# A change to a kernel

A Trainium2 kernel in raw Bass. Each change is traced through the code before it is run; then its result is given, and at the end why.

## The inputs

The reference program's inputs, by name, type and shape:

~~~text
x: float32 [1, 1024, 128]
ctx_768: float32 [1, 6404, 96]
L0_xattn_Wq: float32 [128, 128]
L0_xattn_bq: float32 [128]
L0_xattn_Wk: float32 [96, 128]
L0_xattn_bk: float32 [128]
L0_xattn_Wv: float32 [96, 128]
L0_xattn_bv: float32 [128]
L0_ffn_Wg: float32 [8, 128]
L0_ffn_ln_scale: float32 [8, 128]
L0_ffn_ln_bias: float32 [8, 128]
L0_ffn_W1: float32 [8, 128, 32]
L0_ffn_b1: float32 [8, 32]
L0_ffn_W2: float32 [8, 32, 128]
L0_ffn_b2: float32 [8, 128]
L1_xattn_Wq: float32 [128, 512]
L1_xattn_Wk: float32 [96, 512]
L1_xattn_Wv: float32 [96, 512]
L1_xattn_Wo: float32 [512, 128]
L1_xattn_bo: float32 [128]
L1_ffn_gw: float32 [128, 32]
L1_ffn_gb: float32 [32]
L1_ffn_w1: float32 [32, 128, 64]
L1_ffn_b1: float32 [32, 64]
L1_ffn_w3: float32 [32, 128, 64]
L1_ffn_b3: float32 [32, 64]
L1_ffn_w2: float32 [32, 64, 128]
L1_ffn_b2: float32 [32, 128]
L1_ffn_sw1: float32 [128, 128]
L1_ffn_sb1: float32 [128]
L1_ffn_sw3: float32 [128, 128]
L1_ffn_sb3: float32 [128]
L1_ffn_sw2: float32 [128, 128]
L1_ffn_sb2: float32 [128]
~~~

## The kernel

This version passes the check below. Parts that the changes do not touch are left out, as marked.

~~~python
from contextlib import ExitStack
import concourse.bass as bass
from concourse import mybir
F32 = mybir.dt.float32
F32R = mybir.dt.float32r
BF16 = mybir.dt.bfloat16
U32 = mybir.dt.uint32
ALU = mybir.AluOpType
ACT = mybir.ActivationFunctionType
AX = mybir.AxisListType.X
P = 128
TOK = 1024
TT = TOK // P
HALF = TOK // 2
D = 128
KEYS = 6404
CD = 96
KT = 126
TILES = 51
CH = 3
CHUNKS = TILES // CH
CK = CH * KT
PADDED = TILES * KT
PAD_AT = KEYS - (TILES - 1) * KT
HEADS = 8
HD = 64
# ... lines 27 to 29 left out
E1, H1 = 32, 64
G1 = E1 * H1 // P
GROUPS, TOPK = 8, 4
EPS = 1e-5
PAD_SCORE = -1e30
PAIR_W = 3 * P + 2
BANKS_S = 5
B_KEYS = 2
PAIRS = ((3, 4), (5, 6))
B_MAX = 3
B_AUX, B_ACC = 5, 7
FIRST_PAIRS, FIRST_KP = ((0, 1), (2, 3), (6, 7)), 4
EARLY = (3, 6, 9)
B_LOGITS, B_HIDDEN, B_SPREAD, B_MASK = 0, (1, 2, 3, 6), (5, 1, 2, 3), (7, 0)
GT = 4
GROUPS_H = -(-TILES // GT)
RING = 16
AHEAD = RING - 1
STEPS = TT // 2
PROBS = 2 * GT
LAST_ROWS = KEYS - (TILES - 1) * KT
def group_tiles(c):
    return min(GT, TILES - c * GT)
def rows_of(t):
    return LAST_ROWS if t == TILES - 1 else KT
def block_tiles(b):
    return range(b * GT, b * GT + group_tiles(b))
def projected_in(h, b):
    group = GROUPS_H * h + b + AHEAD
    return group if group < GROUPS_H * HEADS else None
def group_parts(g):
    n = group_tiles(g % GROUPS_H)
    return (0, slice(0, 2)), (1, slice(2, n))
def score_bank(t, half):
    return (2 * (t % GT) + half) % BANKS_S
def adds_to(h, t):
    return TILES * h + max(t, 1)
def key_bank(g):
    return FIRST_KP + g % 2 if g < EARLY[0] else FIRST_KP
def steps_in(h, b):
    group = GROUPS_H * h + b + AHEAD - 1
    if group >= GROUPS_H * HEADS:
        return [], [], []
    steps = [group * STEPS + i for i in range(STEPS)]
    middle = [GROUPS_H * STEPS + b] if h == 0 and b < STEPS else []
    return steps[:2], middle, steps[2:]
def by_vector(h, t):
    return h == HEADS - 1 or t % GT == GT - 1
def vector_done(h, t):
    before = h * (TILES // GT)
    return before + (max(t, 1) if h == HEADS - 1 else (t + 1) // GT)
def vector_adds(h, t):
    before = h * (TILES // GT)
    return before + (max(t, 1) if h == HEADS - 1 else t // GT + 1)
def build_program(nc, x, ctx_rows, ctx_t, a_wq, a_bq, a_wkt, a_bk, a_wv, a_bv,
# ... lines 85 to 88 left out
    with ExitStack() as ctx:
        def sb(name, shape, dt=F32):
            return ctx.enter_context(nc.sbuf_tensor(name, shape, dt))
        def sem(name):
            return ctx.enter_context(nc.semaphore(name))
        def sems(name, n):
            return [sem(f"{name}{i}") for i in range(n)]
        v_dram = nc.dram_tensor("v_scratch", [TILES, KT, HEADS * HD], F32, kind="Internal").ap()
        ps = ctx.enter_context(nc.psum_tensor("ps", [P, 8, HALF], F32))
        ident = sb("ident", [P, P])
        neg_ident = sb("neg_ident", [P, P])
        ones = sb("ones", [P, P])
        iota = sb("iota", [P, E1])
# ... lines 102 to 128 left out
        in_x, in_a, in_wv, in_f0, in_c, in_f1 = (sem(f"in_{n}") for n in ("x", "a", "wv", "f0", "c", "f1"))
# ... lines 130 to 146 left out
        PE_BIAS, PE_LOGITS, PE_HIDDEN, PE_MASK, PE_SPREAD, PE_OUT = 1, 2, (3, 4, 6, 7), 5, 8, 12
# ... lines 148 to 159 left out
        g_step, g_logits, g_exp, g_cw, g_cwt, g_cwtsb, g_spread_ready, g_store = (
            sem(f"g_{n}") for n in ("step", "logits", "exp", "cw", "cwt", "cwtsb", "spread_ready", "store"))
        g_xs, g_whi, g_wlo = sem("g_xs"), sem("g_whi"), sem("g_wlo")
        g_w13 = sems("g_w13", 2)
        g_w, g_u, g_silu, g_h, g_gate, g_hg, g_y, g_fin = (
            sems(f"g_{n}", 2) for n in ("w", "u", "silu", "h", "gate", "hg", "y", "fin"))
        top8 = sb("top8", [P, TT, 8])
        idx8 = sb("idx8", [P, TT, 8], U32)
        idxf8 = sb("idxf8", [P, TT, 8])
        mask_t = v_mem[0:E0, 5 * TOK:6 * TOK]
        hid0 = v_mem[:, 3 * TOK:5 * TOK].rearrange("p (g t) -> p g t", g=G0)
        used = [0]
        def over_ctx(*shape):
            n, at = 1, used[0]
            for m in shape:
                n *= m
            used[0] += n
            flat = ctx_mem[:, at:at + n]
            return flat.rearrange("p (a b) -> p a b", a=shape[0]) if len(shape) == 2 else flat
        gl, gp, cw = over_ctx(TT, E1), over_ctx(TT, E1), over_ctx(TT, E1)
        gm, gs = over_ctx(TT), over_ctx(TT)
        pmax, pmin, qmax, qmin, keep = (over_ctx(TT, GROUPS) for _ in range(5))
        cw_t, cw_r = over_ctx(TOK)[0:E1, :], over_ctx(TOK)[0:E1, :]
        x3_t, ranks = over_ctx(TOK), over_ctx(TT * TOPK * E1)
        pair_w = sb("pair_w", [P, 2, PAIR_W])
        with ExitStack() as first:
            def sb_a(name, shape, dt=F32):
                return first.enter_context(nc.sbuf_tensor(name, shape, dt))
            keys_hl = sb_a("keys_hl", [P, TILES, 2, KT], F32R)
            kslot = sb_a("kslot", [P, CH, 2, KT], F32R)
# ... lines 190 to 221 left out
        with ExitStack() as second:
            def sb_b(name, shape, dt=F32):
                return second.enter_context(nc.sbuf_tensor(name, shape, dt))
# ... lines 225 to 230 left out
        psums_v = xn[0:KT, :, :].rearrange("p t d -> p (t d)").rearrange("p (a b) -> p a b", a=2)
        k_full = probs[HD:P, 0:2, 0:GT * KT].rearrange("p b (n k) -> p b n k", k=KT)
        with ExitStack() as third:
            def sb_c(name, shape, dt=F32):
                return third.enter_context(nc.sbuf_tensor(name, shape, dt))
            parts = sb_c("parts", [P, 2 * TOK + 8 * P], F32R)
            cw_b = sb_c("cw_b", [E1, TOK], BF16)
            cw_3 = sb_c("cw_3", [3 * E1, TOK], BF16)
            silu = sb_c("silu", [P, 2, HALF])
            hgate = sb_c("hgate", [P, 2, HALF])
            gw = sb_c("gw", [P, E1])
            gb = sb_c("gb", [P, E1])
            b2_1 = sb_c("b2_1", [E1, D])
            sb2 = sb_c("sb2", [P, 1])
            spread1 = sb_c("spread1", [3 * E1, G1, P], BF16)
        x_hi, x_lo = parts[:, 0:TOK], parts[:, TOK:2 * TOK]
        w_parts = parts[:, 2 * TOK:2 * TOK + 8 * P].rearrange("p (s a c) -> p s a c", s=2, a=2)
        block = ctx.enter_context(nc.Block())
        crow_v = ctx_rows.rearrange("(n p) c -> n p c", p=KT)
        v_dram_v = v_dram.rearrange("n p (h d) -> h p n d", h=HEADS)
        def f32(ap):
            return ap.bitcast(F32)
        def halves(ap):
            return ap.rearrange("p (a b) -> p a b", a=2)
        def cols(half):
            return slice(half * HALF, (half + 1) * HALF)
        def context_lo(eng, q):
            part = slice(q * CHUNKS, (q + 1) * CHUNKS)
            eng.wait_ge(a_chi, q + 1)
            eng.tensor_tensor(keys_hl[0:CD, part, 1, :], ctx_f.rearrange("p (n k) -> p n k", k=KT)[:, part, :],
                              f32(keys_hl[0:CD, part, 0, :]), ALU.subtract).then_inc(a_clo, 1)
        def flat(ap):
            return ap.rearrange("p a b -> p (a b)")
        def tile_cols(t):
            return slice(t * P, (t + 1) * P)
        @block.sync
        def _(sp):
            sp.dma_start(x_tok[:, :, :], x.rearrange("(t p) d -> p t d", p=P)).then_inc(in_x, 16)
            sp.dma_start(ident[:, :], ident_in).then_inc(in_id, 16)
            for dst, src in ((wq0[:, :], a_wq), (bq0[:, :], a_bq), (wkt0[:, 0:CD], a_wkt), (wkt0[:, CD:CD + 1], a_bk),
                             (wv0[0:CD, 0:D], a_wv), (wv0[CD:CD + 1, 0:D], a_bv)):
                sp.dma_start(dst, src).then_inc(in_a, 16)
            for q in range(CH):
                part = slice(q * CHUNKS * KT, (q + 1) * CHUNKS * KT)
                sp.dma_start(ctx_f[:, part], ctx_t[:, part]).then_inc(in_ctx[q], 16)
            sp.dma_start(wv1_f, c_wv_in).then_inc(in_wv, 16)
            for dst, src in ((w1_in, f0_w1), (sc0, f0_scale), (bi0, f0_bias), (wgt, f0_wgt), (b1_0, f0_b1),
# ... lines 278 to 297 left out
            with sp.Fori(0, CHUNKS - 1) as g:
                k1 = sp.snap(g + 1)
                for j in range(CH):
                    sp.wait_ge(a_lo[j], k1)
                    sp.dma_start(vslot[:, j, 0:CD],
                                 crow_v[bass.ds(g * CH + CH + j, 1)].rearrange("a p c -> p (a c)")).then_inc(a_cslot[j], 16)
            for j in range(CH):
                sp.wait_ge(a_vout[j], 16 * CHUNKS)
# ... lines 306 to 311 left out
                sp.wait_ge(c_kp, GROUPS_H * (h - 1))
                sp.dma_start(wk1[:, h % 2, :], c_wk_in[h]).then_inc(c_wk[h % 2], 16)
                sp.wait_ge(c_attended, TILES * (h - 1))
                sp.dma_start(v_tiles[:, h % 2], v_dram_v[h]).then_inc(c_vload[h % 2], 16)
            sp.wait_ge(c_scored, 2 * TILES * HEADS)
            for dst, src in ((gw[:, :], f1_gw), (gb[:, :], f1_gb), (b2_1[:, :], f1_b2),
                             (sb2[:, :], f1_sb2), (spread1[:, :, :], spread1_in)):
                sp.dma_start(dst, src).then_inc(in_f1, 16)
            def load_up(m, split, s):
                sp.wait_ge(g_wlo, split)
                sp.dma_start(pair_w[:, s, 0:2 * P],
                             f1_pairs[bass.ds(m, 1), :, 0:2 * P].rearrange("a p c -> p (a c)")).then_inc(g_w13[s], 16)
            def load_down(m, used, s):
                for half in range(2):
                    sp.wait_ge(g_y[half], used)
                sp.dma_start(pair_w[:, s, 2 * P:PAIR_W],
                             f1_pairs[bass.ds(m, 1), :, 2 * P:PAIR_W].rearrange("a p c -> p (a c)")).then_inc(g_w[s], 16)
            for s in range(2):
                load_up(2 + s, 1 + s, s)
# ... lines 331 to 338 left out
            for half in range(2):
                sp.wait_ge(g_fin[half], 1)
                sp.dma_start(out_t[:, cols(half)], x3_t[:, cols(half)]).then_inc(g_store, 16)
            sp.wait_ge(g_store, 32)
        @block.gpsimd
        def _(pool):
# ... lines 345 to 368 left out
            with pool.Fori(0, CHUNKS) as g:
                vkeys = pool.snap(g + (CHUNKS + 1))
                k1 = pool.snap(g + 1)
                for j in range(CH):
                    pool.wait_ge(a_vkeys[j], vkeys)
                    pool.wait_ge(a_lo[(j - 1) % CH], k1 if j else g)
                    pool.tensor_tensor(rows_lo[:, j, :], vslot[:, j, 0:CD + 1], f32(rows_hi[:, j, :]),
                                       ALU.subtract).then_inc(a_lo[j], 1)
            pool.wait_ge(attended[CH - 1], CHUNKS)
            pool.memset(f32(q_low[0:HD, :, :]), 0.0).then_inc(q_zero, 1)
            for g in range(AHEAD):
# ... lines 380 to 382 left out
                if g == EARLY[-1]:
                    pool.wait_ge(ln_out, 3 * TT)
                    pool.wait_ge(in_c, 48)
                    pool.tensor_tensor(x_tok[:, :, :], x_tok[:, :, :], bo1[:, :].unsqueeze(1).to_broadcast([P, TT, D]),
                                       ALU.add).then_inc(c_bo, 1)
                    pool.wait_ge(c_bo, 1)
                if g == AHEAD - 1:
# ... lines 390 to 398 left out
                pool.tensor_tensor(ring[HD:P, g, 0:n, 1, :], k_full[:, g % 2, 0:n, :], f32(ring[HD:P, g, 0:n, 0, :]),
                                   ALU.subtract).then_inc(c_klo_first, 1)
            for h in range(HEADS):
                sums = psums[:, h % 2, :]
# ... lines 403 to 421 left out
            def w_lo(m1, s):
                pool.wait_ge(g_whi, m1)
                pool.tensor_tensor(w_parts[:, s, 1, :], pair_w[:, s, 0:2 * P], f32(w_parts[:, s, 0, :]),
                                   ALU.subtract).then_inc(g_wlo, 1)
# ... lines 426 to 432 left out
        def _(act):
            def std_of(n, twice=False):
                act.wait_ge(ln_var, n + 1)
                if twice:
                    act.activation(std[:, :], mean_var[:, :, 1], ACT.Sqrt, bias=eps2_col[:, :],
                                   scale=1.0 + EPS).then_inc(ln_std, 1)
                else:
                    act.activation(std[:, :], mean_var[:, :, 1], ACT.Sqrt, bias=eps_col[:, :]).then_inc(ln_std, 1)
            def turned(n, dst):
                act.wait_ge(tr_psum, 2 * n + 1)
                act.copy(dst[:, 0:HALF], ps[:, 6, :]).then_inc(tr_act, 1)
# ... lines 444 to 457 left out
            def v_keys(n, j):
                act.copy(kslot[0:CD, j, :, :].rearrange("p a k -> p (a k)"),
                         f32(keys_hl[0:CD, bass.ds(n, 1), :, :]).rearrange("p n a k -> p (n a k)")
                         ).then_inc(a_vkeys[j], 1)
            def v_evac(j, k1, sixteen_k):
                act.wait_ge(a_vproj[j], k1)
                act.wait_ge(a_vout[j], sixteen_k)
                act.copy(v_stage[:, j, :], ps[0:KT, 4 + j, :]).then_inc(a_vevac[j], 1)
# ... lines 466 to 478 left out
            def exp0(jj, kv, kp):
                act.wait_ge(a_padd[jj], kp)
                act.wait_ge(a_plo0[jj], kp)
                for half in range(2):
                    u = 2 * jj + half
                    act.wait_ge(scored[u], kv)
                    act.activation(probs0[:, jj, cols(half)], ps[0:KT, u, :], ACT.Exp, scale=float(D) ** -0.5)
            def exp0_hi(jj, kv, kp):
                for half in range(2):
                    u = 2 * jj + half
                    act.wait_ge((a_av0, attended)[half][(jj - 1) % CH], kv if jj else kp)
                    act.activation(p_hi[:, cols(half)], ps[0:KT, u, :], ACT.Exp,
                                   scale=float(D) ** -0.5).then_inc(exped[u], 1)
            def exp_tiles(k, k1, k2):
                exp0(1, k1, k)
                exp0_hi(0, k1, k)
                exp0(2, k1, k)
                exp0_hi(1, k1, k)
                if k2 is not None:
                    exp0(0, k2, k1)
                exp0_hi(2, k1, k)
# ... lines 500 to 505 left out
            def k_first(g):
                n = group_tiles(g % GROUPS_H)
                act.wait_ge(c_kp, g + 1)
                act.copy(ring[:, g, 0:n, 0, :],
                         ps[:, key_bank(g), 0:n * KT].rearrange("p (n k) -> p n k", k=KT)).then_inc(c_khi, 1)
                if g >= 2:
                    act.wait_ge(c_klo_first, g - 1)
                act.copy(k_full[:, g % 2, 0:n, :],
                         ps[HD:P, key_bank(g), 0:n * KT].rearrange("p (n k) -> p n k", k=KT)).then_inc(c_kfull, 1)
# ... lines 515 to 538 left out
            def q_hi(h, half, bank):
                act.wait_ge(c_qproj, 2 * h + half + 1)
                act.copy(q_heads[:, h % 3, cols(half)], ps[:, bank, :]).then_inc(c_qhi, 1)
            def q_rows(h):
                act.wait_ge(c_qhi, 2 * h + 2)
                if h >= 3:
                    act.wait_ge(c_scored, 2 * TILES * (h - 2))
                act.copy(q_low[HD:P, h % 3, :], f32(q_heads[0:HD, h % 3, :])).then_inc(c_qlow, 1)
            def k_hi_parts(g, bank):
                act.wait_ge(c_kp, g + 1)
                for part, tiles in group_parts(g):
                    for half in range(2):
                        ins = act.copy(ring[half * HD:(half + 1) * HD, g % RING, tiles, 0, :],
                                       ps[part * HD:(part + 1) * HD, bank, 0:(tiles.stop - tiles.start) * KT]
                                       .rearrange("p (n k) -> p n k", k=KT))
                ins.then_inc(c_khi, 1)
            def acc_out(h):
                act.wait_ge(c_attended, TILES * (h + 1))
                if h:
                    act.wait_ge(c_out, 2 * h)
                act.copy(acc_raw[:, :], ps[:, B_ACC, :]).then_inc(c_acc, 1)
            for half in range(2):
                q_hi(0, half, FIRST_PAIRS[2][half])
# ... lines 562 to 598 left out
            def w_hi(s, loads, last_up):
                act.wait_ge(g_w13[s], loads)
                if last_up is not None:
                    act.wait_ge(g_u[1], last_up)
                act.copy(w_parts[:, s, 0, :], pair_w[:, s, 0:2 * P]).then_inc(g_whi, 1)
            act.wait_ge(tr_act, 4)
            act.wait_ge(tr_dve, 4)
            act.copy(x_hi, xn_t[:, :]).then_inc(g_xs, 1)
            for s in range(2):
                w_hi(s, 16, None)
            act.wait_ge(g_exp, 1)
            act.activation(gp, gp, ACT.Exp).then_inc(g_exp, 1)
            turned(4, x3_t)
            def act_item(m, s, half, m1, loads):
                if half == 0:
                    act.wait_ge(g_w[s], loads)
                act.wait_ge(g_u[half], m1)
                if not (isinstance(m, int) and m == 0):
                    act.wait_ge(g_h[half], m)
                act.activation(silu[:, half, :], ps[:, half, :], ACT.Silu,
                               bias=pair_w[:, s, 3 * P:3 * P + 1]).then_inc(g_silu[half], 1)
            for half in range(2):
                act_item(0, 0, half, 1, 16)
            w_hi(0, 32, 1)
            act.wait_ge(g_cwt, 1)
            act.copy(halves(cw_t), ps[0:E1, 4:6, :]).then_inc(g_cwtsb, 1)
            def act_pairs(i, last):
                m = [act.snap(2 * i + n) for n in (1, 2, 3)]
                loads = [act.snap(16 * i + n) for n in (16, 32, 48)]
                for n in range(2):
                    for half in range(2):
                        act_item(m[n], 1 - n, half, m[n + 1], loads[n])
                    if not last:
                        w_hi(1 - n, loads[n + 1], m[n + 1])
# ... lines 633 to 636 left out
        def _(dve):
            def layernorm(n, src, dst):
# ... lines 639 to 648 left out
                for t in range(TT):
                    dve.tensor_scalar(dst[:, t, :], src[:, t, :], mean_var[:, t, 0:1], rstd[:, t:t + 1],
                                      ALU.subtract, ALU.mult).then_inc(ln_out, 1)
            def turned(n, dst):
                dve.wait_ge(tr_psum, 2 * n + 2)
                dve.tensor_copy(dst[:, HALF:TOK], ps[:, 7, :]).then_inc(tr_dve, 1)
# ... lines 655 to 660 left out
            dve.wait_ge(a_q, 2)
            dve.tensor_scalar(halves(q0_t), ps[:, 3:5, :], bq0[:, :], None, ALU.add).then_inc(a_qsb, 1)
            context_lo(dve, 1)
            dve.wait_ge(a_qhi, 1)
            dve.tensor_tensor(halves(q_all[0:CD, :]), ps[0:CD, 6:8, :], halves(f32(q_max[0:CD, :])),
                              ALU.subtract).then_inc(a_qlo, 1)
            dve.wait_ge(a_wvs, 1)
            dve.tensor_tensor(wv1_lo[0:CD, :], wv1_f, f32(wv1_hi[0:CD, :]), ALU.subtract).then_inc(a_wvs, 1)
            dve.wait_ge(in_id, 16)
            dve.tensor_scalar(neg_ident[:, :], ident[:, :], -1.0, None, ALU.mult).then_inc(neg_ready, 1)
            for g in range(CHUNKS):
                for i in range(TT):
# ... lines 673 to 675 left out
            dve.wait_ge(max_reduced, TT * CHUNKS)
            dve.tensor_reduce(row_max[:, :], chunk_max0[:, :, :], AX, ALU.max).then_inc(max_found, 1)
            def fill0(n, j):
                dve.tensor_copy(kslot[0:CD + 1, j, :, :].rearrange("p a k -> p (a k)"),
                                f32(keys_hl[0:CD + 1, bass.ds(n, 1), :, :]).rearrange("p n a k -> p (n a k)")
                                ).then_inc(slot_keys[j], 1)
# ... lines 682 to 690 left out
            dve.tensor_tensor(halves(q_shift[CD:CD + 1, :]), ps[CD:CD + 1, 3:5, :], halves(f32(q_max[CD:CD + 1, :])),
                              ALU.add).then_inc(shifted, 1)
            def context_rows_hi(j, k, k16):
                dve.wait_ge(a_cslot[j], k16)
                dve.wait_ge(attended[j], k)
                dve.tensor_copy(rows_hi[:, j, :], vslot[:, j, 0:CD + 1]).then_inc(a_vkeys[j], 1)
            def probs_lo(j, k1):
                for half in range(2):
                    dve.wait_ge(exped[2 * j + half], k1)
                    dve.tensor_tensor(p_lo[:, cols(half)], probs0[:, j, cols(half)], f32(p_hi[:, cols(half)]),
                                      ALU.subtract).then_inc((a_plo0, a_padd)[half][j], 1)
            with dve.Fori(0, CHUNKS - 1) as g:
                k1 = dve.snap(g + 1)
# ... lines 704 to 768 left out
            def q_lo(h, half, bank):
                dve.wait_ge(c_qhi, 2 * h + half + 1)
                q = q_heads[HD:P, h % 3, cols(half)]
                dve.tensor_tensor(q, ps[HD:P, bank, :], f32(q), ALU.subtract).then_inc(c_qlo, 1)
            def k_lo(g, bank):
                dve.wait_ge(c_khi, g + 1)
                for part, tiles in group_parts(g):
                    rows = slice(part * HD, (part + 1) * HD)
                    ins = dve.tensor_tensor(ring[HD:P, g % RING, tiles, 1, :],
                                            ps[rows, bank, 0:(tiles.stop - tiles.start) * KT]
                                            .rearrange("p (n k) -> p n k", k=KT),
                                            f32(ring[rows, g % RING, tiles, 0, :]), ALU.subtract)
                ins.then_inc(c_klo, 1)
            def maxima(step, count, banks):
                g, i = step // STEPS, 2 * (step % STEPS)
                h, c = divmod(g, GROUPS_H)
                dve.wait_ge(c_max, 2 * count + 2)
                dve.tensor_reduce(chunk_max[:, h % 2, i:i + 2, c], ps[:, banks[0]:banks[1] + 1, 0:group_tiles(c) * KT], AX,
                                  ALU.max).then_inc(c_reduced, 1)
            def row_maxima(h, count):
                dve.wait_ge(c_reduced, count)
                dve.tensor_reduce(row_max[:, :], chunk_max[:, h % 2, :, :], AX, ALU.max).then_inc(c_found, 1)
            def shift(h):
                dve.wait_ge(c_row, h + 1)
                for half in range(2):
                    tiles = TT // 2
                    dve.tensor_tensor(q_low[0:TT, h % 3, cols(half)].rearrange("p (t c) -> p t c", c=P),
                                      ps[0:TT, B_AUX, 0:P].unsqueeze(1).to_broadcast([TT, tiles, P]),
                                      diag[:, half * tiles:(half + 1) * tiles].unsqueeze(2).to_broadcast([TT, tiles, P]),
                                      ALU.mult).then_inc(c_shift, 1)
            def reciprocals(h):
                dve.wait_ge(c_sums, h + 1)
                if h:
                    dve.wait_ge(c_x, 2 * h)
                dve.reciprocal(rden[:, :], ps[:, B_AUX, 0:TT]).then_inc(c_rden, 1)
            def add_output(h, part, banks):
                dve.wait_ge(c_out, 2 * h + part + 1)
                dve.wait_ge(c_rden, h + 1)
                if h == 0 and part == 0:
                    dve.wait_ge(c_bo, 1)
                for u in (2 * part, 2 * part + 1):
                    for half in range(2):
                        t = half * (TT // 2) + u
                        ins = dve.scalar_tensor_tensor(out=x_tok[:, t, :], in0=ps[:, banks[half], tile_cols(u % 2)],
                                                       scalar=rden[:, t:t + 1], in1=x_tok[:, t, :],
                                                       op0=ALU.mult, op1=ALU.add)
                ins.then_inc(c_x, 1)
# ... lines 816 to 823 left out
            def add_rows(h, t):
# ... lines 825 to 828 left out
                if t > first:
                    dve.wait_ge(c_sumd, vector_adds(h, t) - 1)
                    dve.tensor_tensor(sums[0:r, :], sums[0:r, :], new[0:r, :], ALU.add).then_inc(c_sumd, 1)
                    return
                if h >= 2:
# ... lines 834 to 836 left out
                else:
                    dve.tensor_tensor(sums, probs[0:KT, (n - 1) % PROBS, HALF:TOK], new, ALU.add).then_inc(c_sumd, 1)
            count = GROUPS_H * STEPS
            for h in range(HEADS):
# ... lines 841 to 879 left out
            steps = [0]
            def link(ins):
                steps[0] += 1
                ins.then_inc(g_step, 1)
                dve.wait_ge(g_step, steps[0])
            dve.wait_ge(g_logits, 1)
            logits = ps[:, 0, 0:TT * E1].rearrange("p (t e) -> p t e", e=E1)
            def over(col, *shape):
                return col.unsqueeze(len(shape)).to_broadcast([P, *shape])
            dve.wait_ge(in_f1, 16 * 5)
            link(dve.tensor_tensor(gl, logits, gb[:, :].unsqueeze(1).to_broadcast([P, TT, E1]), ALU.add))
            link(dve.tensor_reduce(gm, gl, AX, ALU.max))
            dve.tensor_tensor(gp, gl, over(gm, TT, E1), ALU.subtract).then_inc(g_exp, 1)
            turned(4, x3_t)
            dve.wait_ge(g_exp, 2)
            link(dve.tensor_reduce(gs, gp, AX, ALU.add))
# ... lines 896 to 901 left out
            link(dve.tensor_tensor(qmin, members[:, :, :, 2], members[:, :, :, 3], ALU.min))
            link(dve.tensor_tensor(pmin, pmin, qmin, ALU.max))
            link(dve.tensor_tensor(qmin, pmax, qmax, ALU.min))
            link(dve.tensor_tensor(pmax, pmax, qmax, ALU.max))
            link(dve.tensor_tensor(pmin, pmin, qmin, ALU.max))
            link(dve.tensor_tensor(pmax, pmax, pmin, ALU.add))
            def first_four(values, width, chosen):
                for t in range(TT):
                    ins = dve.max(top8[:, t, :], values[:, t, :])
                link(ins)
                for t in range(TT):
                    ins = dve.max_index(idx8[:, t, :], top8[:, t, :], values[:, t, :])
                link(ins)
                link(dve.tensor_copy(idxf8[:, :, :], idx8[:, :, :]))
                hits = ranks[:, 0:TT * TOPK * width].rearrange("p (t r e) -> p t r e", t=TT, r=TOPK)
                link(dve.tensor_tensor(hits, iota[:, 0:width].unsqueeze(1).unsqueeze(1).to_broadcast([P, TT, TOPK, width]),
                                       idxf8[:, :, 0:TOPK].unsqueeze(3).to_broadcast([P, TT, TOPK, width]), ALU.is_equal))
                link(dve.tensor_reduce(chosen, hits.rearrange("p t r e -> p t e r"), AX, ALU.add))
            def gated(m, s, half, m1, shared=False):
                dve.wait_ge(g_silu[half], m1)
                if not shared:
                    dve.wait_ge(g_y[half], m)
                ins = dve.scalar_tensor_tensor(out=hgate[:, half, :], in0=ps[:, 2 + half, :],
                                               scalar=pair_w[:, s, 3 * P + 1:3 * P + 2], in1=silu[:, half, :],
                                               op0=ALU.add, op1=ALU.mult)
                ins.then_inc(g_h[half], 1)
                if not shared:
                    dve.wait_ge(g_h[half], m1)
                    dve.wait_ge(g_gate[half], m)
                    dve.tensor_tensor(hgate[:, half, :], ps[:, 4 + half, :], hgate[:, half, :],
                                      ALU.mult).then_inc(g_hg[half], 1)
            first_four(pmax, GROUPS, keep)
            for half in range(2):
                gated(0, 0, half, 1, shared=True)
            link(dve.tensor_scalar(keep, keep, 2.0, -2.0, ALU.mult, ALU.add))
            link(dve.tensor_tensor(gp.rearrange("p t (g m) -> p t g m", m=E1 // GROUPS), members,
                                   over(keep, TT, GROUPS, E1 // GROUPS), ALU.add))
            first_four(gp, E1, cw)
            dve.tensor_tensor(cw, cw, gl, ALU.mult).then_inc(g_cw, 1)
            dve.wait_ge(g_cwtsb, 1)
            link(dve.tensor_copy(cw_3[0:E1, :], cw_t))
            link(dve.tensor_tensor(cw_r, cw_t, cw_3[0:E1, :], ALU.subtract))
            link(dve.tensor_copy(cw_b[:, :], cw_r))
            link(dve.tensor_copy(cw_3[E1:2 * E1, :], cw_b[:, :]))
            link(dve.tensor_tensor(cw_r, cw_r, cw_b[:, :], ALU.subtract))
            dve.tensor_copy(cw_3[2 * E1:3 * E1, :], cw_r).then_inc(g_spread_ready, 1)
            with dve.Fori(0, G1 // 2) as i:
                m = [dve.snap(2 * i + n) for n in (1, 2, 3)]
                for n in range(2):
                    for half in range(2):
                        gated(m[n], 1 - n, half, m[n + 1])
            for half in range(2):
                dve.wait_ge(g_y[half], G1 + 1)
                dve.scalar_tensor_tensor(out=x3_t[:, cols(half)], in0=ps[:, 6 + half, :], scalar=sb2[:, :],
                                         in1=x3_t[:, cols(half)], op0=ALU.add, op1=ALU.add).then_inc(g_fin[half], 1)
        @block.tensor
        def _(pe):
            def turn(n, src, layernorm=None):
                for t in range(TT):
                    if layernorm is not None:
                        pe.wait_ge(ln_out, layernorm * TT + t + 1)
                    ins = pe.transpose(ps[:, 6 + t // 4, tile_cols(t % 4)], src[:, t, :], ident[:, :])
                    if t % 4 == 3:
                        ins.then_inc(tr_psum, 1)
            def turned(n):
                pe.wait_ge(tr_act, n + 1)
                pe.wait_ge(tr_dve, n + 1)
# ... lines 969 to 980 left out
            for g in range(CHUNKS):
                for i in range(TT):
# ... lines 983 to 986 left out
                    if i in (2, 4, 6):
# ... lines 988 to 997 left out
                        pe.matmul(v, kslot[0:CD, j, 0, :], wv1_lo[0:CD, :], start=False, stop=False)
                        pe.matmul(v, kslot[0:CD, j, 1, :], wv1_hi[0:CD, :], start=False, stop=True).then_inc(a_vproj[j], 1)
            pe.wait_ge(max_found, 1)
            pe.wait_ge(neg_ready, 1)
# ... lines 1002 to 1006 left out
            def scores0(jj, kv, kp):
                pe.wait_ge(slot_keys[jj], kv)
                for half in range(2):
                    u = 2 * jj + half
                    pe.wait_ge(exped[u], kp)
                    s = ps[0:KT, u, :]
                    pe.matmul(s, kslot[0:CD + 1, jj, 0, :], q_shift[0:CD + 1, cols(half)], start=True, stop=False)
                    pe.matmul(s, kslot[0:CD, jj, 0, :], q_all[0:CD, cols(half)], start=False, stop=False)
                    pe.matmul(s, kslot[0:CD + 1, jj, 1, :], q_pad[0:CD + 1, cols(half)], start=False,
                              stop=True).then_inc(scored[u], 1)
            def attend0(j, k1):
                pe.wait_ge(a_lo[j], k1)
                for half in range(2):
                    o = ps[0:CD + 1, 6 + half, :]
                    pe.wait_ge((a_plo0, a_padd)[half][j], k1)
                    pe.matmul(o, rows_hi[:, j, :], p_hi[:, cols(half)], start=False, stop=False, skip_group_check=True)
                    pe.matmul(o, rows_lo[:, j, :], p_hi[:, cols(half)], start=False, stop=False, skip_group_check=True)
                    pe.matmul(o, rows_hi[:, j, :], p_lo[:, cols(half)], start=False, stop=False,
                              skip_group_check=True).then_inc((a_av0, attended)[half][j], 1)
# ... lines 1026 to 1029 left out
            def chunk0(k, k1, k2):
                scores0(2, k1, k)
                attend0(0, k1)
                if k2 is not None:
                    scores0(0, k2, k1)
                attend0(1, k1)
                if k2 is not None:
                    scores0(1, k2, k1)
                attend0(2, k1)
# ... lines 1039 to 1075 left out
            def hidden(n):
                g, half = n // 2, n % 2
                pe.matmul(ps[:, B_HIDDEN[n], :], w1s[:, tile_cols(g)], xn_t[:, cols(half)], start=True, stop=True).then_inc(f_pe, 1)
# ... lines 1079 to 1094 left out
            def out(t):
                return ps[:, B_MASK[t // 4], tile_cols(t % 4)]
# ... lines 1097 to 1110 left out
            def q_proj(h, half, bank):
                if half == 0:
                    pe.wait_ge(c_wq[h % 2], 16 * (h // 2 + 1))
                pe.matmul(ps[:, bank, :], wq1[:, h % 2, :], xn_t[:, cols(half)], start=True, stop=True).then_inc(c_qproj, 1)
            def k_proj_parts(g, bank):
                h, c = divmod(g, GROUPS_H)
                if c == 0:
                    pe.wait_ge(c_wk[h % 2], 16 * (h // 2 + 1))
                for part, tiles in group_parts(g):
                    at, width = (c * GT + tiles.start) * KT, (tiles.stop - tiles.start) * KT
                    ins = pe.matmul(ps[part * HD:(part + 1) * HD, bank, 0:width], wk1[:, h % 2, 0:HD],
                                    ctx_f[:, at:at + width], start=True, stop=True)
                ins.then_inc(c_kp, 1)
            def max_scores(step, banks):
                g, i = step // STEPS, 2 * (step % STEPS)
                h, c = divmod(g, GROUPS_H)
                pe.wait_ge(c_khi, g + 1)
                pe.wait_ge(c_qhi, 2 * h + 2)
                pe.wait_ge(c_qlow, h + 1)
                for half, q in enumerate((q_heads, q_low)):
                    rows = slice(half * HD, (half + 1) * HD)
                    pe.matmul(ps[:, banks[half], 0:group_tiles(c) * KT], q[rows, h % 3, tile_cols(i + half)],
                              ring[rows, g % RING, 0:group_tiles(c), 0, :], start=True, stop=True).then_inc(c_max, 1)
            def row_shift(h):
                pe.wait_ge(c_found, h + 1)
                pe.matmul(ps[0:TT, B_AUX, 0:P], row_max[:, :], neg_ident[:, :], start=True, stop=True).then_inc(c_row, 1)
# ... lines 1137 to 1177 left out
            def sum_rows(h):
                pe.wait_ge(c_sum, adds_to(h, TILES - 1 if h == HEADS - 1 else TILES))
                pe.wait_ge(c_sumd, vector_done(h, TILES - 1))
                for t in range(TT):
                    rows = psums[:, h % 2, tile_cols(t)]
                    if h == HEADS - 1 and t >= TT // 2:
                        rows = psums_v[:, h % 2, tile_cols(t - TT // 2)]
                    ins = pe.matmul(ps[:, B_AUX, t:t + 1], rows, ones[0:KT, 0:1], start=True, stop=True)
                ins.then_inc(c_sums, 1)
            def project_out(h, part, banks):
                if part == 0:
                    pe.wait_ge(c_acc, h + 1)
                    pe.wait_ge(c_rden, h + 1)
                for u in (2 * part, 2 * part + 1):
                    for half in range(2):
                        rows = slice(half * HD, (half + 1) * HD)
                        ins = pe.matmul(ps[:, banks[half], tile_cols(u % 2)], acc_raw[rows, tile_cols(u)], wo1[rows, h, :],
                                        start=True, stop=True)
                ins.then_inc(c_out, 1)
# ... lines 1197 to 1270 left out
            pe.wait_ge(c_x, 2 * HEADS - 2)
            sum_rows(HEADS - 1)
            for part in range(2):
                project_out(HEADS - 1, part, PAIRS[part])
            turn(3, xn, 3)
            turned(3)
            pe.wait_ge(in_f1, 16 * 5)
            for t in range(TT):
                o = ps[:, 0, t * E1:(t + 1) * E1]
                ins = pe.matmul(o, xn_t[:, tile_cols(t)], gw[:, :], start=True, stop=True)
            ins.then_inc(g_logits, 1)
            turn(4, x_tok)
            def up(m, s, half, m1, shared=False):
                pe.wait_ge(g_wlo, m1)
                if not shared:
                    pe.wait_ge(g_h[half], m)
                for w in range(2):
                    o = ps[:, 2 * w + half, :]
                    hi, lo = w_parts[:, s, 0, tile_cols(w)], w_parts[:, s, 1, tile_cols(w)]
                    pe.matmul(o, hi, x_hi[:, cols(half)], start=True, stop=False)
                    pe.matmul(o, hi, x_lo[:, cols(half)], start=False, stop=False)
                    ins = pe.matmul(o, lo, x_hi[:, cols(half)], start=False, stop=True)
                ins.then_inc(g_u[half], 1)
            def gate(pair, half):
                pe.wait_ge(g_hg[half], pair)
                pe.matmul(ps[:, 4 + half, :], spread1[:, bass.ds(pair, 1), :].rearrange("p a c -> p (a c)"),
                          cw_3[:, cols(half)], start=True, stop=True).then_inc(g_gate[half], 1)
            def down(s, half, ready, count, start=False, stop=False):
                pe.wait_ge(ready[half], count)
                pe.matmul(ps[:, 6 + half, :], pair_w[:, s, 2 * P:3 * P], hgate[:, half, :], start=start, stop=stop,
                          skip_group_check=True).then_inc(g_y[half], 1)
            pe.wait_ge(g_step, 1)
            pe.wait_ge(g_xs, 2)
            for half in range(2):
                up(0, 0, half, 1, shared=True)
            turned(4)
            for half in range(2):
                down(0, half, g_h, 1, start=True)
            up(1, 1, 0, 2)
            pe.wait_ge(g_cw, 1)
            for t in range(TT):
                ins = pe.transpose(ps[0:E1, 4 + t // 4, tile_cols(t % 4)], cw[:, t, :], ident[:, :])
            ins.then_inc(g_cwt, 1)
            pe.wait_ge(g_cwtsb, 1)
            for half in range(2):
                pe.matmul(ps[:, 6 + half, :], b2_1[:, :], cw_t[:, cols(half)], start=False, stop=False, skip_group_check=True)
            pe.wait_ge(g_spread_ready, 1)
            gate(0, 0)
            def two_pairs(i, last):
                m1, m2 = pe.snap(2 * i + 1), pe.snap(2 * i + 2)
                m3 = pe.snap(2 * i + 3)
                up(m1, 1, 1, m2)
                gate(m1 - 1, 1)
                down(1, 0, g_hg, m1)
                up(m2, 0, 0, m3)
                gate(m1, 0)
                down(1, 1, g_hg, m1)
                up(m2, 0, 1, m3)
                gate(m1, 1)
                down(0, 0, g_hg, m2, stop=last)
                if not last:
                    up(m3, 1, 0, pe.snap(2 * i + 4))
                    gate(m2, 0)
                down(0, 1, g_hg, m2, stop=last)
            with pe.Fori(0, G1 // 2 - 1) as i:
                two_pairs(i, False)
            two_pairs(G1 // 2 - 1, True)
def kernel(**inputs):
    import numpy as np
    import concourse.bacc as bacc
    import ml_dtypes
    from concourse.bass_utils import run_bass_kernel_spmd
    a = {n: np.asarray(v) for n, v in inputs.items()}
    c = np.ascontiguousarray
    context = a["ctx_768"][0]
    context = np.concatenate([context, context[KEYS - (PADDED - KEYS):]], 0)
    w1, w3, w2 = a["L1_ffn_w1"], a["L1_ffn_w3"], a["L1_ffn_w2"]
# ... lines 1348 to 1353 left out
    wq = a["L1_xattn_Wq"].reshape(D, HEADS, HD).transpose(1, 0, 2)
    wk = a["L1_xattn_Wk"].reshape(CD, HEADS, HD).transpose(1, 0, 2)
    wo = a["L1_xattn_Wo"].reshape(HEADS, HD, D).transpose(1, 0, 2)
    spread0 = np.zeros((E0, G0, P), np.float32)
    for e in range(E0):
        spread0[e, e // EG0, (e % EG0) * H0:(e % EG0 + 1) * H0] = 1.0
    spread1 = np.zeros((3 * E1, G1, P), ml_dtypes.bfloat16)
    for e in range(E1):
        for part in range(3):
            spread1[part * E1 + e, e // 2, (e % 2) * H1:(e % 2 + 1) * H1] = 1.0
    arrays = {
        "x": a["x"][0],
        "ctx_rows": context,
        "ctx_t": context.T,
        "a_wq": a["L0_xattn_Wq"],
        "a_bq": a["L0_xattn_bq"].reshape(D, 1),
# ... lines 1370 to 1384 left out
        "c_bo": np.tile(a["L1_xattn_bo"], (P, 1)),
        "f1_gw": a["L1_ffn_gw"],
        "f1_gb": np.tile(a["L1_ffn_gb"], (P, 1)),
        "f1_pairs": np.stack(pairs[-1:] + pairs[:-1]),
        "f1_b2": a["L1_ffn_b2"],
        "f1_sb2": a["L1_ffn_sb2"].reshape(D, 1),
        "ident": np.eye(P, dtype=np.float32),
        "iota": np.tile(np.arange(E1, dtype=np.float32), (P, 1)),
        "spread0": spread0,
        "spread1": spread1,
    }
    arrays = {f"in_{n}": c(v) for n, v in arrays.items()}
    nc = bacc.Bacc("TRN2", target_bir_lowering=False, num_devices=1)
    args = [nc.dram_tensor(n, v.shape, mybir.dt.from_np(v.dtype), kind="ExternalInput").ap() for n, v in arrays.items()]
    out_t = nc.dram_tensor("out_t", [D, TOK], F32, kind="ExternalOutput").ap()
    build_program(nc, *args, out_t)
# ... lines 1401 to 1403 left out
~~~

## The check

Each version is built for the chip and then run in the instruction-level simulator with its race detector on. The run must end, and the outputs must be finite and agree with the reference within bounds. A version can fail by a data race, a semaphore race, a deadlock, NaN or inf, wrong values, a read of memory that it has not written, or a refusal by the build. The simulator fills memory that was never written with NaN and refuses most reads of bytes that still belong to an earlier tile.

## Change 1, to the kernel above

~~~diff
--- before.py
+++ after.py
@@ -3,7 +3,6 @@
 from concourse import mybir
 F32 = mybir.dt.float32
 F32R = mybir.dt.float32r
-BF16 = mybir.dt.bfloat16
 U32 = mybir.dt.uint32
 ALU = mybir.AluOpType
 ACT = mybir.ActivationFunctionType
@@ -33,6 +32,7 @@
 EPS = 1e-5
 PAD_SCORE = -1e30
 PAIR_W = 3 * P + 2
+MARK, UNUSED = 9.0, -9.0
 BANKS_S = 5
 B_KEYS = 2
 PAIRS = ((3, 4), (5, 6))
@@ -179,8 +179,8 @@
         gl, gp, cw = over_ctx(TT, E1), over_ctx(TT, E1), over_ctx(TT, E1)
         gm, gs = over_ctx(TT), over_ctx(TT)
         pmax, pmin, qmax, qmin, keep = (over_ctx(TT, GROUPS) for _ in range(5))
-        cw_t, cw_r = over_ctx(TOK)[0:E1, :], over_ctx(TOK)[0:E1, :]
-        x3_t, ranks = over_ctx(TOK), over_ctx(TT * TOPK * E1)
+        cw_t = over_ctx(TOK)[0:E1, :]
+        x3_t = over_ctx(TOK)
         pair_w = sb("pair_w", [P, 2, PAIR_W])
         with ExitStack() as first:
             def sb_a(name, shape, dt=F32):
@@ -234,15 +234,15 @@
             def sb_c(name, shape, dt=F32):
                 return third.enter_context(nc.sbuf_tensor(name, shape, dt))
             parts = sb_c("parts", [P, 2 * TOK + 8 * P], F32R)
-            cw_b = sb_c("cw_b", [E1, TOK], BF16)
-            cw_3 = sb_c("cw_3", [3 * E1, TOK], BF16)
+            cw_parts = sb_c("cw_parts", [2 * E1, TOK], F32R)
+            spread1 = sb_c("spread1", [2 * E1, G1, P], F32R)
             silu = sb_c("silu", [P, 2, HALF])
             hgate = sb_c("hgate", [P, 2, HALF])
+            spread_raw = sb_c("spread_raw", [2 * E1, G1 * P])
             gw = sb_c("gw", [P, E1])
             gb = sb_c("gb", [P, E1])
             b2_1 = sb_c("b2_1", [E1, D])
             sb2 = sb_c("sb2", [P, 1])
-            spread1 = sb_c("spread1", [3 * E1, G1, P], BF16)
         x_hi, x_lo = parts[:, 0:TOK], parts[:, TOK:2 * TOK]
         w_parts = parts[:, 2 * TOK:2 * TOK + 8 * P].rearrange("p (s a c) -> p s a c", s=2, a=2)
         block = ctx.enter_context(nc.Block())
@@ -315,7 +315,7 @@
                 sp.dma_start(v_tiles[:, h % 2], v_dram_v[h]).then_inc(c_vload[h % 2], 16)
             sp.wait_ge(c_scored, 2 * TILES * HEADS)
             for dst, src in ((gw[:, :], f1_gw), (gb[:, :], f1_gb), (b2_1[:, :], f1_b2),
-                             (sb2[:, :], f1_sb2), (spread1[:, :, :], spread1_in)):
+                             (sb2[:, :], f1_sb2), (spread_raw[0:E1, :], spread1_in), (spread_raw[E1:2 * E1, :], spread1_in)):
                 sp.dma_start(dst, src).then_inc(in_f1, 16)
             def load_up(m, split, s):
                 sp.wait_ge(g_wlo, split)
@@ -606,6 +606,8 @@
             act.copy(x_hi, xn_t[:, :]).then_inc(g_xs, 1)
             for s in range(2):
                 w_hi(s, 16, None)
+            act.wait_ge(in_f1, 16 * 6)
+            act.copy(spread1[:, :, :].rearrange("p a c -> p (a c)"), spread_raw[:, :])
             act.wait_ge(g_exp, 1)
             act.activation(gp, gp, ACT.Exp).then_inc(g_exp, 1)
             turned(4, x3_t)
@@ -621,6 +623,7 @@
                 act_item(0, 0, half, 1, 16)
             w_hi(0, 32, 1)
             act.wait_ge(g_cwt, 1)
+            act.copy(halves(cw_parts[0:E1, :]), ps[0:E1, 4:6, :]).then_inc(g_cwtsb, 1)
             act.copy(halves(cw_t), ps[0:E1, 4:6, :]).then_inc(g_cwtsb, 1)
             def act_pairs(i, last):
                 m = [act.snap(2 * i + n) for n in (1, 2, 3)]
@@ -886,7 +889,7 @@
             logits = ps[:, 0, 0:TT * E1].rearrange("p (t e) -> p t e", e=E1)
             def over(col, *shape):
                 return col.unsqueeze(len(shape)).to_broadcast([P, *shape])
-            dve.wait_ge(in_f1, 16 * 5)
+            dve.wait_ge(in_f1, 16 * 6)
             link(dve.tensor_tensor(gl, logits, gb[:, :].unsqueeze(1).to_broadcast([P, TT, E1]), ALU.add))
             link(dve.tensor_reduce(gm, gl, AX, ALU.max))
             dve.tensor_tensor(gp, gl, over(gm, TT, E1), ALU.subtract).then_inc(g_exp, 1)
@@ -905,18 +908,14 @@
             link(dve.tensor_tensor(pmax, pmax, qmax, ALU.max))
             link(dve.tensor_tensor(pmin, pmin, qmin, ALU.max))
             link(dve.tensor_tensor(pmax, pmax, pmin, ALU.add))
-            def first_four(values, width, chosen):
+            def first_four(values, width, marked):
                 for t in range(TT):
                     ins = dve.max(top8[:, t, :], values[:, t, :])
                 link(ins)
+                link(dve.memset(top8[:, :, TOPK:8], UNUSED))
                 for t in range(TT):
-                    ins = dve.max_index(idx8[:, t, :], top8[:, t, :], values[:, t, :])
+                    ins = dve.match_replace(marked[:, t, :], top8[:, t, :], values[:, t, :], MARK)
                 link(ins)
-                link(dve.tensor_copy(idxf8[:, :, :], idx8[:, :, :]))
-                hits = ranks[:, 0:TT * TOPK * width].rearrange("p (t r e) -> p t r e", t=TT, r=TOPK)
-                link(dve.tensor_tensor(hits, iota[:, 0:width].unsqueeze(1).unsqueeze(1).to_broadcast([P, TT, TOPK, width]),
-                                       idxf8[:, :, 0:TOPK].unsqueeze(3).to_broadcast([P, TT, TOPK, width]), ALU.is_equal))
-                link(dve.tensor_reduce(chosen, hits.rearrange("p t r e -> p t e r"), AX, ALU.add))
             def gated(m, s, half, m1, shared=False):
                 dve.wait_ge(g_silu[half], m1)
                 if not shared:
@@ -933,18 +932,14 @@
             first_four(pmax, GROUPS, keep)
             for half in range(2):
                 gated(0, 0, half, 1, shared=True)
-            link(dve.tensor_scalar(keep, keep, 2.0, -2.0, ALU.mult, ALU.add))
+            link(dve.tensor_scalar(keep, keep, MARK, 2.0, ALU.not_equal, ALU.mult))
             link(dve.tensor_tensor(gp.rearrange("p t (g m) -> p t g m", m=E1 // GROUPS), members,
-                                   over(keep, TT, GROUPS, E1 // GROUPS), ALU.add))
+                                   over(keep, TT, GROUPS, E1 // GROUPS), ALU.subtract))
             first_four(gp, E1, cw)
-            dve.tensor_tensor(cw, cw, gl, ALU.mult).then_inc(g_cw, 1)
+            dve.scalar_tensor_tensor(out=cw, in0=cw, scalar=MARK, in1=gl, op0=ALU.is_equal, op1=ALU.mult).then_inc(g_cw, 1)
             dve.wait_ge(g_cwtsb, 1)
-            link(dve.tensor_copy(cw_3[0:E1, :], cw_t))
-            link(dve.tensor_tensor(cw_r, cw_t, cw_3[0:E1, :], ALU.subtract))
-            link(dve.tensor_copy(cw_b[:, :], cw_r))
-            link(dve.tensor_copy(cw_3[E1:2 * E1, :], cw_b[:, :]))
-            link(dve.tensor_tensor(cw_r, cw_r, cw_b[:, :], ALU.subtract))
-            dve.tensor_copy(cw_3[2 * E1:3 * E1, :], cw_r).then_inc(g_spread_ready, 1)
+            dve.tensor_tensor(halves(cw_parts[E1:2 * E1, :]), ps[0:E1, 4:6, :], halves(f32(cw_parts[0:E1, :])),
+                              ALU.subtract).then_inc(g_spread_ready, 1)
             with dve.Fori(0, G1 // 2) as i:
                 m = [dve.snap(2 * i + n) for n in (1, 2, 3)]
                 for n in range(2):
@@ -1274,7 +1269,7 @@
                 project_out(HEADS - 1, part, PAIRS[part])
             turn(3, xn, 3)
             turned(3)
-            pe.wait_ge(in_f1, 16 * 5)
+            pe.wait_ge(in_f1, 16 * 6)
             for t in range(TT):
                 o = ps[:, 0, t * E1:(t + 1) * E1]
                 ins = pe.matmul(o, xn_t[:, tile_cols(t)], gw[:, :], start=True, stop=True)
@@ -1292,9 +1287,10 @@
                     ins = pe.matmul(o, lo, x_hi[:, cols(half)], start=False, stop=True)
                 ins.then_inc(g_u[half], 1)
             def gate(pair, half):
-                pe.wait_ge(g_hg[half], pair)
-                pe.matmul(ps[:, 4 + half, :], spread1[:, bass.ds(pair, 1), :].rearrange("p a c -> p (a c)"),
-                          cw_3[:, cols(half)], start=True, stop=True).then_inc(g_gate[half], 1)
+                if pair:
+                    pe.wait_ge(g_hg[half], pair)
+                pe.matmul(ps[:, 4 + half, :], spread1[:, pair, :],
+                          cw_parts[:, cols(half)], start=True, stop=True).then_inc(g_gate[half], 1)
             def down(s, half, ready, count, start=False, stop=False):
                 pe.wait_ge(ready[half], count)
                 pe.matmul(ps[:, 6 + half, :], pair_w[:, s, 2 * P:3 * P], hgate[:, half, :], start=start, stop=stop,
@@ -1311,14 +1307,13 @@
             for t in range(TT):
                 ins = pe.transpose(ps[0:E1, 4 + t // 4, tile_cols(t % 4)], cw[:, t, :], ident[:, :])
             ins.then_inc(g_cwt, 1)
-            pe.wait_ge(g_cwtsb, 1)
+            pe.wait_ge(g_cwtsb, 2)
             for half in range(2):
                 pe.matmul(ps[:, 6 + half, :], b2_1[:, :], cw_t[:, cols(half)], start=False, stop=False, skip_group_check=True)
             pe.wait_ge(g_spread_ready, 1)
             gate(0, 0)
             def two_pairs(i, last):
-                m1, m2 = pe.snap(2 * i + 1), pe.snap(2 * i + 2)
-                m3 = pe.snap(2 * i + 3)
+                m1, m2, m3 = 2 * i + 1, 2 * i + 2, 2 * i + 3
                 up(m1, 1, 1, m2)
                 gate(m1 - 1, 1)
                 down(1, 0, g_hg, m1)
@@ -1329,16 +1324,14 @@
                 gate(m1, 1)
                 down(0, 0, g_hg, m2, stop=last)
                 if not last:
-                    up(m3, 1, 0, pe.snap(2 * i + 4))
+                    up(m3, 1, 0, 2 * i + 4)
                     gate(m2, 0)
                 down(0, 1, g_hg, m2, stop=last)
-            with pe.Fori(0, G1 // 2 - 1) as i:
-                two_pairs(i, False)
-            two_pairs(G1 // 2 - 1, True)
+            for i in range(G1 // 2):
+                two_pairs(i, i == G1 // 2 - 1)
 def kernel(**inputs):
     import numpy as np
     import concourse.bacc as bacc
-    import ml_dtypes
     from concourse.bass_utils import run_bass_kernel_spmd
     a = {n: np.asarray(v) for n, v in inputs.items()}
     c = np.ascontiguousarray
@@ -1357,10 +1350,9 @@
     spread0 = np.zeros((E0, G0, P), np.float32)
     for e in range(E0):
         spread0[e, e // EG0, (e % EG0) * H0:(e % EG0 + 1) * H0] = 1.0
-    spread1 = np.zeros((3 * E1, G1, P), ml_dtypes.bfloat16)
+    spread1 = np.zeros((E1, G1, P), np.float32)
     for e in range(E1):
-        for part in range(3):
-            spread1[part * E1 + e, e // 2, (e % 2) * H1:(e % 2 + 1) * H1] = 1.0
+        spread1[e, e // 2, (e % 2) * H1:(e % 2 + 1) * H1] = 1.0
     arrays = {
         "x": a["x"][0],
         "ctx_rows": context,
@@ -1391,7 +1383,7 @@
         "ident": np.eye(P, dtype=np.float32),
         "iota": np.tile(np.arange(E1, dtype=np.float32), (P, 1)),
         "spread0": spread0,
-        "spread1": spread1,
+        "spread1": spread1.reshape(E1, G1 * P),
     }
     arrays = {f"in_{n}": c(v) for n, v in arrays.items()}
     nc = bacc.Bacc("TRN2", target_bir_lowering=False, num_devices=1)
~~~

### Trace

1. Hunks in order.
- `BF16` import dropped; `MARK, UNUSED = 9.0, -9.0` added.
- `over_ctx`: `cw_r` and `ranks` go, and `x3_t` moves down.
- Third stack: `cw_b`, `cw_3` and BF16 `spread1` become F32R `cw_parts` [64,1024], F32R `spread1` [64,16,128] and F32 `spread_raw` [64,2048].
- SP: six `in_f1` loads. ACT: waits 96 and copies `spread_raw` to `spread1`. ACT: a second evacuation of banks 4:6, so `g_cwtsb` reaches 2.
- DVE: `in_f1` wait 96; `first_four` by `match_replace`; new keep and cw formulas; one subtraction replaces the six cw splits.
- PE: `in_f1` 96; `gate` on new operands; `g_cwtsb` 2; `two_pairs` unrolled in Python.
- Host: `spread1` array is [32, 2048] fp32.

2. Offsets in `over_ctx`. `gl, gp, cw` take 3·256 = 768 elements, `gm, gs` 16, five groups 320: 1104. `cw_t` is 1104..2128 and `x3_t` 2128..3152 (it was 3152..4176). No overlap among these. `x3_t` is first written by `turned(4, x3_t)`, after PE's `turn(4, x_tok)`, which follows the last head. `ctx_f` was last read by key projections for scores long before. Some lines that name `ctx_mem` are left out; the printed ones leave the range free.

3. Space. Removed per partition: 2048 + 2048 + 4096 = 8192 bytes. Added: 4096 + 8192 + 8192 = 20480. The third stack is about 12288+4096+8192+4096+4096+8192+128+128+512+4 = 41.7 KB. It reuses the closed second stack, where the ring alone (16·4·2·126·4 = 64512 bytes) is larger if it lives there; those allocations are left out.

4. Do the early SP loads land on live bytes? They start after `sp.wait_ge(c_scored, 2 * TILES * HEADS)`, while attention may still run. The loaded buffers began at 24576 in the third stack before; now `spread_raw` begins at 32768 and the last ends near 41.7 KB. A 64512-byte ring that starts at or below 24576 covers both. `spread_raw` stands after `hgate`, so the loaded buffers are still together at the end. The second stack's order is left out, so this stays a small open risk.

5. `in_f1`. The list is gw, gb, b2, sb2 and two halves of `spread_raw`: 6·16 = 96. The waits on ACT, DVE and PE all name `16 * 6`, the full total, so no partial DMA count can satisfy them. Each destination [32, 2048] equals the host array's reshape. SP needs only `c_scored` first, so ACT's new wait cannot join a cycle.

6. `spread1` on ACT has no increment. Does PE see it? It precedes `act.activation(gp, ...)` and both `g_cwtsb` copies on ACT. The Trainium skill's PSUM page states ScalarE queues are strict FIFO, and the passing `exp0` likewise relies on the later `exped` increment to cover `probs0`. PE waits `g_cwtsb` 2 before `gate(0, 0)`, so the copy is covered. The bytes under `spread1` (16384..24576) are written after `tr_act` 4 and `tr_dve` 4, that is after head 7's output became `xn`. Closed by those waits. Values 0 and 1 survive F32R rounding.

7. `first_four(pmax, GROUPS, keep)`: `max` gives 8 sorted values per t; `link` waits; memset sets slots 4..7 to -9; `link` waits; `match_replace` writes `marked` with 9.0 at the first match of each of four values. Can -9 or 9 occur naturally? `gp` is an exponential of value minus maximum, at most 1, and a sum of two is at most 2; masked ones lie in [-2,-1]. Neither collides. Width is 8 or 32, at least 8. A duplicated value in top8 marks a second occurrence, which keeps the count at four.

8. Formulas. `keep` = 2·(keep != 9): 0 for chosen, 2 otherwise; then `members` minus it gives the old 0 or -2 offset. `first_four(gp, E1, cw)` leaves 9 at four experts; `is_equal` gives 1, times `gl`: the former product. The final `link` inside `first_four` orders `match_replace` before the in-place operation. Every link is self-counted, and PE's `g_step` 1 is still the logits read.

9. `cw_parts`. ACT writes hi on partitions 0..31 from banks 4,5 and increments `g_cwtsb` to 1. DVE waits 1, then computes ps minus hi into 32..63 and increments `g_spread_ready`. Both SBUF/PSUM inputs start at partition 0; output starts at 32, like the passing `q_lo`-style moves between quadrants. One PSUM input, legal. Hi plus lo keeps the value to well beyond one F32R part. Contraction: 64 rows, both F32R, all written by rounding producers.

10. Concurrent reads: after `g_cwtsb` 1, DVE reads `ps[0:E1, 4:6, :]` while ACT's second copy reads the same banks for `cw_t`. Is that a fault? No bytes are written by either, so there is no memory race between them. The Trainium skill's PSUM page does say that ScalarE-read with VectorE-read on one bank × quadrant raises a collision on the chip, and nothing orders these two. Whether the simulator's detector counts two reads is not shown by the printed lines. This is the riskiest place and remains open.

11. Overwrite of banks 4,5: `gate(0, 0)` writes bank 4 after `g_cwtsb` 2 and `g_spread_ready` 1, so both readers are finished; `gate(0, 1)` comes later. `cw_t` reads by PE follow `g_cwtsb` 2. Closed.

12. Unrolled PE. i=0: m1,m2,m3 = 1,2,3; `gate(0,1)` skips a wait that was for 0; `gate(1,0)` waits `g_hg[0]` 1, which DVE raised after reading bank 4. i=3: 7,8,9, with `gate(8,0)` at the end. i=7: 15,16,17, last; gates reach pair 15 at most, inside 16. `up(16, 0, 1, 17)` waits `g_wlo` 17 as before. Counts match the DVE and ACT loops, so no hang.

13. Leftover names. `cw_r`, `cw_3`, `ranks` and `BF16` have no printed use left. Among the printed lines `idx8` is merely idle.

14. Weighing: nothing certain fails. The riskiest new access is DVE's read of banks 4,5 beside ACT's `cw_t` copy; as both only read, and PE's overwrite is held by `pe.wait_ge(g_cwtsb, 2)` and `pe.wait_ge(g_spread_ready, 1)`, a pass is forecast. If it fails, a bank conflict or a race over reused bytes is likeliest.

Verdict before the run: it passes the check (chance of passing: 69 in 100).

### Result

The version failed with a data race.

~~~text
PsumBankConflict: PSUM bank conflict (core 0): DVE READ(ps) and the earlier Activation READ(ps) both use PSUM bank 4, partitions 0-31, and nothing orders them: the earlier instruction is Activation instruction #1572 and engine DVE is only synchronized with Activation instructions through #1571.
Prior Instruction I-4294 : ACT TensorCopy out=[dt.float32@ctx_mem_set+1104:[[6426, 32], [1, 1024]]] in=[dt.float32@ps_set+2048:[[4096, 32], [1, 1024]]]  update:S[g_cwtsb]++1
Current Instruction I-6703 : DVE TensorTensor wait:S[g_cwtsb]>=1 out=[dt.float32r@cw_parts_set+32768:[[1024, 32], [1, 1024]]] in=[dt.float32@ps_set+2048:[[4096, 32], [1, 1024]], dt.float32@cw_parts_set:[[1024, 32], [1, 1024]]] op=AluOpType.subtract  update:S[g_spread_ready]++1
~~~

## Trying a fix

Step 10 found it: the message pairs DVE's subtraction, I-6703, with ACT's `cw_t` copy, #1572, on bank 4; DVE's wait for `g_cwtsb` 1 covers only #1571. The wait must count both copies, as PE's already does.

~~~diff
--- before.py
+++ after.py
@@ -938,5 +938,5 @@
             first_four(gp, E1, cw)
             dve.scalar_tensor_tensor(out=cw, in0=cw, scalar=MARK, in1=gl, op0=ALU.is_equal, op1=ALU.mult).then_inc(g_cw, 1)
-            dve.wait_ge(g_cwtsb, 1)
+            dve.wait_ge(g_cwtsb, 2)
             dve.tensor_tensor(halves(cw_parts[E1:2 * E1, :]), ps[0:E1, 4:6, :], halves(f32(cw_parts[0:E1, :])),
                               ALU.subtract).then_inc(g_spread_ready, 1)
~~~

Both ACT copies increment `g_cwtsb`, so 2 is reached only after ACT has left banks 4 and 5. Those copies need only `g_cwt`, which PE raises before it waits for `g_spread_ready`, so no cycle arises. PE's `gate(0, 0)` still follows the subtraction. What remains is a fault hidden behind this stop, in the unrolled gates or in the numerical bounds; neither shows in the printed lines. Chance of passing: 88 in 100.

The patched version passed the check.

The run confirms that one wait count clears the conflict with no deadlock and that the outputs stay within bounds; the patched version was not run on a chip. The patch cures the fault and keeps the whole change. It gives up only the overlap of DVE's subtraction with ACT's `cw_t` copy, which the bank forbids. Counting both copies was not the only way to order the pair: by the printed lines an ACT wait for `g_spread_ready` before that copy would do it too.

## Why change 1 failed

The Trainium skill's PSUM page gives the rule: it measured ScalarE-read with VectorE-read on one bank and quadrant raising `PSUM_COLLISION`. If the two reads overlap on a chip, the run goes on to its end and reports an error, and the colliding reads mostly return wrong data.

Before the change ACT evacuated these banks once, and DVE's split of the weights read `cw_t` in SBUF, so a wait for a single increment was enough.

The trace in hindsight. Step 10 had the exact pair. It then left open whether the detector counts two reads, and step 14 let "as both only read" turn it into a pass. The page quoted in step 10 already makes read against read a collision, and the result shows that the check reports such a PSUM bank conflict as a data race.

Step 14's closing waits, `pe.wait_ge(g_cwtsb, 2)` and `pe.wait_ge(g_spread_ready, 1)`, stand on PE. They protect the readers from the overwrite, as step 11 says, and order nothing between ACT and DVE.

Step 9 names the wrong precedent: `q_lo` reads and writes partitions `HD:P` and moves nothing between quadrants. The passing move is in `k_lo`, whose part 0 reads rows 0-63 and writes `ring[HD:P]`. The slip did not affect the result.

The recounted numbers hold: the third stack is 41732 bytes, the ring 64512, and `cw_t` starts at 1104. The open risk of step 4, reused bytes, was not the fault: the patched version passes with those allocations unchanged.

To carry over. When a change gives an engine its own access to a PSUM bank, check that some wait orders it against every access to that bank × quadrant by another engine, later ones included. Two reads collide as a read and a write do.
